# A change to a kernel

A Trainium2 kernel in Tile for eight cores. Each change is traced through the code before it is run; then its result is given, and at the end why.

## The inputs

From the reference program:

~~~python
kernel_name = 'mk_adaln_d1_jaxref_r8_f36996'
_drawn_inputs = setup_float32
def setup_float32(seed: int=0):
    np.random.seed(seed)
    _w = jnp.asarray
    def _L0_attn_setup():
        import jax, jax.numpy as jnp
        import numpy as np
        NH = 16
        key = jax.random.key(0)
        ks = jax.random.split(key, 5)
        B, T, D = (2, 256, 256)
        scale = 0.02
        return {'x': jax.random.normal(ks[0], (B, T, D), dtype=jnp.float32), 'Wq': jax.random.normal(ks[1], (D, D), dtype=jnp.float32) * scale, 'Wk': jax.random.normal(ks[2], (D, D), dtype=jnp.float32) * scale, 'Wv': jax.random.normal(ks[3], (D, D), dtype=jnp.float32) * scale, 'Wo': jax.random.normal(ks[4], (D, D), dtype=jnp.float32) * scale}
    _L0_attn_in = _L0_attn_setup()
    def _L0_ffn_setup():
        import jax, jax.numpy as jnp
        import numpy as np
        TOP_K = 2
        key = jax.random.key(0)
        ks = jax.random.split(key, 5)
        B, S, D, F, E = (2, 128, 256, 512, 8)
        scale_in = 1.0 / np.sqrt(D)
        scale_f = 1.0 / np.sqrt(F)
        return {'hidden_states': jax.random.normal(ks[0], (B, S, D), dtype=jnp.float32), 'gate_w': jax.random.normal(ks[1], (D, E), dtype=jnp.float32) * scale_in, 'w1': jax.random.normal(ks[2], (E, D, F), dtype=jnp.float32) * scale_in, 'w3': jax.random.normal(ks[3], (E, D, F), dtype=jnp.float32) * scale_in, 'w2': jax.random.normal(ks[4], (E, F, D), dtype=jnp.float32) * scale_f}
    _L0_ffn_in = _L0_ffn_setup()
    _L0_c = _w((lambda *s: np.random.randn(*s).astype(np.float32) * 0.05)(4, 256))
    _L0_wmod = _w((lambda *s: np.random.randn(*s).astype(np.float32) * 0.05)(256, 6 * 256) * 256 ** (-0.5))
    _d = {'L0_attn_x': _L0_attn_in['x'], 'L0_attn_Wq': _L0_attn_in['Wq'], 'L0_attn_Wk': _L0_attn_in['Wk'], 'L0_attn_Wv': _L0_attn_in['Wv'], 'L0_attn_Wo': _L0_attn_in['Wo'], 'L0_ffn_gate_w': _L0_ffn_in['gate_w'], 'L0_ffn_w1': _L0_ffn_in['w1'], 'L0_ffn_w3': _L0_ffn_in['w3'], 'L0_ffn_w2': _L0_ffn_in['w2'], 'L0_c': _L0_c, 'L0_wmod': _L0_wmod}
    _x0 = _d['L0_attn_x']
    _d['L0_attn_x'] = jax.random.normal(jax.random.fold_in(jax.random.key(0), 1), (4, 512, 256), dtype=_x0.dtype)
    del _x0
    return _d
def setup_float32(seed=0):
    import zlib
    import numpy as np
    out = dict(_drawn_inputs(seed))
    spreads = {}
    factors = {'L0_attn_Wq': 8.0, 'L0_attn_Wk': 8.0, 'L0_attn_Wv': 8.0, 'L0_attn_Wo': 8.0}
    for name, (base, spread) in spreads.items():
        noise = np.random.default_rng([zlib.crc32(name.encode()), seed]).standard_normal(out[name].shape)
        drawn = base * np.exp(spread * noise) if base else spread * noise
        out[name] = jnp.asarray(drawn.astype(out[name].dtype))
    for name, factor in factors.items():
        out[name] = (out[name] * factor).astype(out[name].dtype)
    return out
def setup_inputs():
    return {k: jnp.asarray(v).astype(jnp.bfloat16) for k, v in setup_float32(0).items()}
~~~

## The kernel

This version passes the check below.

~~~python
import numpy as np
import ml_dtypes
import concourse.bass as bass
from concourse import mybir
F32 = mybir.dt.float32
BF16 = mybir.dt.bfloat16
ACT = mybir.ActivationFunctionType
ALU = mybir.AluOpType
AX = mybir.AxisListType
NE = 8
OV_ENGINES = tuple(mybir.ALL_ENGINES)
CAP = 64
def input_shard_spec():
    return {
        "L0_attn_x": (("core_a", "core_b"), None, None),
        "L0_c": (("core_a", "core_b"), None),
    }
def kernel(tc, ins, outs):
    nc = tc.nc
    x, c = ins["L0_attn_x"], ins["L0_c"]
    wq, wk, wv, wo = (ins["L0_attn_W" + n] for n in "qkvo")
    gw, w1, w3, w2 = (ins["L0_ffn_" + n] for n in ("gate_w", "w1", "w3", "w2"))
    wmod = ins["L0_wmod"]
    out = outs[0]
    p = np.arange(128)
    k32 = np.arange(32)
    cb = np.zeros((128, 456), np.float32)
    cb[:, 0:128] = np.eye(128)
    cb[:, 128:136] = np.arange(8)[None, :]
    cb[:, 136:264] = (p[:, None] < p[None, :])
    cb[:, 264:328] = np.arange(1, 65)[None, :]
    cb[:, 328] = 1.0
    cbt = nc.inline_tensor(cb.astype(ml_dtypes.bfloat16), name="const_bf")
    ce = np.zeros((32, 11, 128), np.float32)
    for g in range(4):
        ce[:, g, :] = (p[None, :] == 32 * g + k32[:, None])
        ce[g, 4, :] = (p // 32 == g)
        ce[g, 5, :] = np.where(p >= 32 * (g + 1), -30000.0, 0.0)
    ce[:, 6, 0:32] = np.where(k32[None, :] > k32[:, None], -30000.0, 0.0)
    ce[:, 6, 32:64] = np.where(k32[None, :] < k32[:, None], -30000.0, 0.0)
    for par in range(2):
        ce[par, 7 + par, :] = -1.0
        ce[par, 9 + par, :] = -1.0
        for g in range(1, 4):
            ce[2 + g, 9 + par, :] = (p // 32 == g)
    cet = nc.inline_tensor(np.tile(ce.reshape(32, 11 * 128), (4, 1)).astype(ml_dtypes.bfloat16), name="const_mask")
    cf = np.zeros((2, 128, 6), np.float32)
    even = ((p // 16) % 2 == 0).astype(np.float32)
    for h in range(2):
        cf[h, :, 0] = 0.25 * even
        cf[h, :, 1] = 0.25 * (1 - even)
        cf[h, :, 2] = h
        cf[h, :, 3] = 1 - h
        cf[h, :, 4] = -30000.0 * (1 - h)
        cf[h, :, 5] = -30000.0 * h
    cft = nc.inline_tensor(cf.reshape(256, 6), name="const_f")
    h = nc.sync.snap(nc.sync.partition_id() % 2)
    ha = nc.scalar.snap(nc.scalar.partition_id() % 2)
    with (
        tc.sbuf_pool(name="sb", bufs=1) as sb,
        tc.sbuf_pool(name="wk", bufs=3) as wkp,
        tc.psum_pool(name="psA", bufs=6) as psA,
        tc.psum_pool(name="psB", bufs=2) as psB,
    ):
        def pa(dt=F32, n=512):
            return psA.tile([128, n], dt, name="pa", tag="a")
        def pb(shape, dt=F32):
            return psB.tile(shape, dt, name="pb", tag="b")
        dz = sb.tile([128, 512], BF16, name="dz")
        nc.vector.memset(dz[:], 0.0)
        def keep_warm(n, cols=512):
            t = pb([128, 512])
            for _ in range(n):
                nc.tensor.matmul(t[:, 0:cols], lhsT=dz[:, 0:128], rhs=dz[:, 0:cols], start=True, stop=True)
        xb = sb.tile([128, 4, 256], BF16, name="xb")
        cbs = sb.tile([128, 456], BF16, name="cbs")
        ces = sb.tile([128, 11, 128], BF16, name="ces")
        cfs = sb.tile([128, 6], F32, name="cfs")
        wn = sb.tile([128, 4, 2, 256], BF16, name="wn")
        cT = sb.tile([128, 2], BF16, name="cT")
        wm = sb.tile([128, 2, 1536], BF16, name="wm")
        gws = sb.tile([128, 2, 8], BF16, name="gws")
        xr = x[0]
        wmr = wmod.rearrange("(k p) n -> p k n", p=128)
        nc.gpsimd.dma_start(out=cbs[:], in_=cbt[:, :])
        nc.sync.dma_start(out=xb[:, 0, :], in_=xr[bass.ds(h * 128, 128), :])
        nc.scalar.dma_start(out=xb[:, 1, :], in_=xr[bass.ds((1 - ha) * 128, 128), :])
        nc.sync.dma_start(out=xb[:, 2, :], in_=xr[bass.ds((3 - h) * 128, 128), :])
        nc.scalar.dma_start(out=xb[:, 3, :], in_=xr[bass.ds((2 - 2 * ha) * 128, 128), :])
        nc.sync.dma_start(out=wn[:, 1], in_=wk.rearrange("(k p) i -> p k i", p=128))
        nc.scalar.dma_start(out=cT[:], in_=c[0, :].rearrange("(k p) -> p k", p=128))
        nc.sync.dma_start(out=wn[:, 0], in_=wq.rearrange("(k p) i -> p k i", p=128))
        nc.scalar.dma_start(out=wm[:, :, 0:512], in_=wmr[:, :, 0:512])
        nc.sync.dma_start(out=cfs[:], in_=cft[bass.ds(h * 128, 128), :])
        nc.sync.dma_start(out=wn[:, 2], in_=wv.rearrange("(k p) i -> p k i", p=128))
        nc.sync.dma_start(out=ces[:].rearrange("p a b -> p (a b)"), in_=cet[:, :])
        nc.gpsimd.dma_start(out=gws[:], in_=gw.rearrange("(k p) e -> p k e", p=128))
        nc.sync.dma_start(out=wm[:, :, 512:1536], in_=wmr[:, :, 512:1536])
        nc.sync.dma_start(out=wn[:, 3], in_=wo.rearrange("(k p) i -> p k i", p=128))
        w1s, w3s, w2s = [], [], []
        for e in range(NE):
            a = sb.tile([128, 2, 512], BF16, name=f"w1_{e}")
            b = sb.tile([128, 2, 512], BF16, name=f"w3_{e}")
            d = sb.tile([128, 4, 256], BF16, name=f"w2_{e}")
            nc.sync.dma_start(out=a[:], in_=w1[e].rearrange("(k p) f -> p k f", p=128))
            nc.sync.dma_start(out=b[:], in_=w3[e].rearrange("(k p) f -> p k f", p=128))
            nc.sync.dma_start(out=d[:], in_=w2[e].rearrange("(k p) f -> p k f", p=128))
            w1s.append(a); w3s.append(b); w2s.append(d)
        ident = cbs[:, 0:128]
        iota8 = cbs[:, 128:136]
        before = cbs[:, 136:264]
        iota64 = cbs[:, 264:328]
        ones1 = cbs[:, 328:329]
        order = tc.manual_schedule(engines={mybir.EngineType.PE, mybir.EngineType.DVE, mybir.EngineType.Activation, mybir.EngineType.Pool})
        order.__enter__()
        keep_warm(11)
        warm = sb.tile([128, 1], F32, name="warm")
        nc.gpsimd.memset(warm[:], 0.0)
        nc.scalar.activation(warm[:], warm[:], ACT.Tanh)
        th = sb.tile([128, 2], F32, name="th")
        sc = sb.tile([128, 2], BF16, name="sc")
        mod = sb.tile([128, 12], F32, name="mod")
        def mod_cols(js):
            modp = pb([128, 12])
            for j in js:
                for k in range(2):
                    nc.tensor.matmul(modp[:, j:j + 1], lhsT=wm[:, k, j * 128:(j + 1) * 128],
                                     rhs=sc[:, k:k + 1], start=(k == 0), stop=(k == 1))
            return modp
        wT = sb.tile([128, 4, 2, 256], BF16, name="wT")
        def wtrans_pe(w, src):
            t = pb([128, 2, 256], BF16)
            for k in range(2):
                for oc in range(2):
                    nc.tensor.transpose(t[:, k, oc * 128:(oc + 1) * 128],
                                        src[:, oc, k * 128:(k + 1) * 128], ident)
            return t
        def wtrans(w, src):
            nc.scalar.copy(wT[:, w], wtrans_pe(w, src)[:])
        Va = sb.tile([128, 4, 16, 17], BF16, name="Va")
        mt = sb.tile([128, 2, 2, 4, 32], BF16, name="mt")
        nc.gpsimd.memset(mt[:], 0.0)
        for g in range(1, 4):
            nc.gpsimd.memset(mt[0:32 * g, :, :, :, 2 + g], -30000.0)
        nc.gpsimd.memset(Va[:], 1.0)
        st = sb.tile([128, 4, 6], F32, name="st")
        mv = sb.tile([128, 4, 2], F32, name="mv")
        rs = sb.tile([128, 4], F32, name="rs")
        mhalf = sb.tile([128, 4], F32, name="mhalf")
        nc.gpsimd.memset(mhalf[:], -0.5)
        xn = sb.tile([128, 4, 256], BF16, name="xn")
        hT = sb.tile([128, 2, 512], BF16, name="hT")
        def rstd(dst, var, n):
            t = wkp.tile([128, n], F32, name="rt", tag=f"rt{n}")
            nc.vector.tensor_scalar(t[:], var, 1e-5, None, ALU.add)
            nc.gpsimd.tensor_tensor(dst, t[:], mhalf[:, 0:n], ALU.pow)
        def stats(i):
            nc.vector.bn_stats(st[:, i, :], xb[:, i, :])
            nc.vector.bn_aggr(mv[:, i, :], st[:, i, :])
        stats(0)
        stats(1)
        stats(2)
        stats(3)
        rstd(rs[:], mv[:, :, 1], 4)
        wtrans(1, wn[:, 1])
        nc.scalar.activation(th[:], cT[:], ACT.Tanh, scale=0.5)
        nc.vector.tensor_scalar(th[:], th[:], 0.5, 0.5, ALU.mult, ALU.add)
        nc.vector.tensor_tensor(sc[:], th[:], cT[:], ALU.mult)
        keep_warm(1)
        wtrans(0, wn[:, 0])
        keep_warm(1)
        modp = mod_cols(range(4))
        nmr = sb.tile([128, 4], F32, name="nmr")
        tps = [pa(BF16, 512) for _ in range(2)]
        nc.vector.scalar_tensor_tensor(nmr[:], mv[:, :, 0], -1.0, rs[:], ALU.mult, ALU.mult)
        nc.scalar.activation(xn[:, 1, :], xb[:, 1, :], ACT.Identity, scale=rs[:, 1:2], bias=nmr[:, 1:2])
        for i in (0, 2, 3):
            nc.vector.tensor_scalar(xn[:, i, :], xb[:, i, :], mv[:, i, 0:1], rs[:, i:i + 1], ALU.subtract, ALU.mult)
        nc.vector.tensor_copy(mod[:, 0:2], modp[:, 0:2])
        nc.vector.tensor_scalar(mod[:, 2:4], modp[:, 2:4], 1.0, None, ALU.add)
        keep_warm(1)
        for i in (0, 2, 1, 3):
            for k in range(2):
                nc.tensor.transpose(tps[k][:, i * 128:(i + 1) * 128], xn[:, i, k * 128:(k + 1) * 128], ident)
        wtrans_v = wtrans_pe(2, wn[:, 2])
        nc.vector.tensor_scalar(hT[:, 0, :], tps[0][:], mod[:, 2:3], mod[:, 0:1], ALU.mult, ALU.add)
        nc.scalar.activation(hT[:, 1, :], tps[1][:], ACT.Identity, scale=mod[:, 3:4], bias=mod[:, 1:2])
        hx = sb.tile([128, 2, 128], BF16, name="hx")
        def make_hx():
            nc.vector.tensor_scalar(hx[:], hT[:, :, 0:128], cfs[:, 2:3], None, ALU.mult)
            nc.vector.scalar_tensor_tensor(hx[:], hT[:, :, 256:384], cfs[:, 3:4], hx[:], ALU.mult, ALU.add)
        ih = sb.tile([128, 2, 128], BF16, name="ih")
        for i in range(2):
            nc.gpsimd.tensor_scalar(ih[:, i], ident, cfs[:, 2 + i:3 + i], None, ALU.mult)
        xc = sb.tile([128, 2, 256], BF16, name="xc")
        for i in range(2):
            nc.gpsimd.tensor_scalar(xc[:, i], xb[:, 2 * i, :], mv[:, 2 * i, 0:1], None, ALU.subtract)
        scb = sb.tile([128, 2, 128], BF16, name="scb")
        nc.gpsimd.tensor_copy(scb[:], sc[:].unsqueeze(2).to_broadcast([128, 2, 128]))
        KT = sb.tile([128, 2, 512], BF16, name="KT")
        Qm = sb.tile([128, 2, 2, 3, 128], BF16, name="Qm")
        Vx = sb.tile([128, 2, 272], BF16, name="Vx")
        mT = sb.tile([128, 2, 3, 128], BF16, name="mT")
        def qkproj(cc):
            kp = pa()
            qp = pa()[:, 0:256].rearrange("p (s t) -> p s t", s=2)
            for k in range(2):
                nc.tensor.matmul(qp, lhsT=wT[:, 0, k, cc * 128:(cc + 1) * 128],
                                 rhs=hT[:, k, :].rearrange("p (a b t) -> p a b t", a=2, b=2)[:, :, 0],
                                 start=(k == 0), stop=(k == 1))
            nc.vector.tensor_scalar(Qm[:, 0, cc, 0:2, :], qp, cfs[:, 0:1], None, ALU.mult)
            nc.vector.tensor_scalar(Qm[:, 1, cc, 0:2, :], qp, cfs[:, 1:2], None, ALU.mult)
            for k in range(2):
                nc.tensor.matmul(kp[:], lhsT=wT[:, 1, k, cc * 128:(cc + 1) * 128], rhs=hT[:, k, :],
                                 start=(k == 0), stop=(k == 1))
            nc.scalar.copy(KT[:, cc], kp[:])
        def qxproj():
            qx = pb([128, 2, 128])
            for cc in range(2):
                for k in range(2):
                    nc.tensor.matmul(qx[:, cc], lhsT=wT[:, 0, k, cc * 128:(cc + 1) * 128], rhs=hx[:, k, :],
                                     start=(k == 0), stop=(k == 1), skip_group_check=True)
            nc.vector.tensor_scalar(Qm[:, 0, :, 2, :], qx[:], cfs[:, 0:1], None, ALU.mult)
            nc.scalar.activation(Qm[:, 1, :, 2, :], qx[:], ACT.Copy, scale=cfs[:, 1:2])
        def vproj():
            for b2 in range(2):
                vp = pa().rearrange("p (b o) -> p b o", b=2)
                for i in range(2):
                    for k in range(2):
                        t0 = (2 * b2 + i) * 128
                        nc.tensor.matmul(vp[:, i, :], lhsT=hT[:, k, t0:t0 + 128], rhs=wT[:, 2, k, :],
                                         start=(k == 0), stop=(k == 1), skip_group_check=True)
                nc.scalar.copy(Va[:, 2 * b2:2 * b2 + 2, :, 0:16], vp.rearrange("p b (h d) -> p b h d", h=16))
        def vxs():
            for sl in range(2):
                nc.gpsimd.tensor_scalar(Vx[:, sl, :], Va[:, 3].rearrange("p h d -> p (h d)"),
                                        cfs[:, 2 + sl:3 + sl], None, ALU.mult)
        def clamp(dst, src, shape, nm):
            m = sb.tile(shape, F32, name=nm + "m")
            s = sb.tile(shape, F32, name=nm + "s")
            g = sb.tile(shape, F32, name=nm + "g")
            nc.gpsimd.tensor_scalar(m[:], src, 0.25, None, ALU.max)
            nc.gpsimd.tensor_scalar(s[:], src, -0.25, None, ALU.min)
            nc.gpsimd.tensor_scalar(g[:], src, 0.0, None, ALU.is_ge)
            nc.gpsimd.tensor_tensor(m[:], m[:], s[:], ALU.subtract)
            nc.gpsimd.tensor_tensor(m[:], m[:], g[:], ALU.mult)
            nc.gpsimd.tensor_tensor(dst, m[:], s[:], ALU.add)
        ga = sb.tile([128, 2], F32, name="ga")
        gb = sb.tile([128, 256], F32, name="gb")
        wog = sb.tile([128, 2, 256], BF16, name="wog")
        sbb = sb.tile([128, 2, 128], BF16, name="sbb")
        ones = sb.tile([128, 128], BF16, name="ones")
        gwc = sb.tile([128, 2, 8], BF16, name="gwc")
        gk = sb.tile([128, 2, 8], F32, name="gk")
        def gate_consts():
            t = pb([128, 2, 8])
            for k in range(2):
                nc.tensor.matmul(t[:, 0], lhsT=ones[:], rhs=gwc[:, k], start=(k == 0), stop=(k == 1), skip_group_check=True)
            for k in range(2):
                nc.tensor.matmul(t[:, 1], lhsT=sbb[:, k], rhs=gws[:, k], start=(k == 0), stop=(k == 1), skip_group_check=True)
            nc.scalar.copy(gk[:], t[:])
        gbraw = sb.tile([128, 256], F32, name="gbraw")
        def mod_rest():
            modp2 = pb([128, 512])
            for j in range(4, 10):
                for k in range(2):
                    nc.tensor.matmul(modp2[:, j:j + 1], lhsT=wm[:, k, j * 128:(j + 1) * 128],
                                     rhs=sc[:, k:k + 1], start=(k == 0), stop=(k == 1), skip_group_check=True)
            for k in range(2):
                nc.tensor.matmul(modp2[:, 256:512], lhsT=scb[:, k, :], rhs=wm[:, k, 1280:1536],
                                 start=(k == 0), stop=(k == 1), skip_group_check=True)
            mr = sb.tile([128, 6], F32, name="mr")
            nc.scalar.copy(mr[:], modp2[:, 4:10])
            nc.scalar.copy(gbraw[:], modp2[:, 256:512])
            nc.gpsimd.tensor_copy(mod[:, 6:8], mr[:, 2:4])
            nc.gpsimd.tensor_scalar(mod[:, 8:10], mr[:, 4:6], 1.0, None, ALU.add)
            nc.gpsimd.memset(ones[:], 1.0)
            nc.gpsimd.tensor_copy(sbb[:], mr[:, 2:4].unsqueeze(2).to_broadcast([128, 2, 128]))
            for k in range(2):
                nc.gpsimd.tensor_scalar(gwc[:, k], gws[:, k], mod[:, 8 + k:9 + k], None, ALU.mult)
            clamp(ga[:], mr[:, 0:2], [128, 2], "ga")
        def wog_make():
            for oc in range(2):
                nc.gpsimd.tensor_scalar(wog[:, oc, :], wn[:, 3, oc, :], ga[:, oc:oc + 1], None, ALU.mult)
        mpa = sb.tile([128, 2, 4, 2], F32, name="mpa")
        mpd = sb.tile([128, 2, 4, 2, 2], F32, name="mpd")
        mpx = sb.tile([128, 2, 4, 2], F32, name="mpx")
        def kblk(r0, cc, kb, n=1):
            return KT[r0:r0 + 32, cc, kb * 128:(kb + n) * 128]
        def mmt(r0, o, l, r, st, sp):
            return lambda: nc.tensor.matmul(o, lhsT=l, rhs=r, start=st, stop=sp, tile_position=(r0, 0),
                                            skip_group_check=True)
        def p1(kind, cc, rp):
            mm = []
            rgs = (2 * rp, 2 * rp + 1)
            bk = {rg: pa() for rg in rgs}
            def score(rg, par, c0, c1, slot, kb, st, sp):
                r0 = 32 * rg
                mm.append(mmt(r0, bk[rg][:, c0:c1], Qm[r0:r0 + 32, par, cc, slot, :],
                              KT[r0:r0 + 32, cc, kb * 128:kb * 128 + c1 - c0], st, sp))
            if kind == "a":
                for par in range(2):
                    for rg in rgs:
                        score(rg, par, par * 256, par * 256 + 256, 1, 0, par == 0, True)
            elif kind == "x":
                for par in range(2):
                    for rg in rgs:
                        score(rg, par, par * 128, par * 128 + 128, 2, 3, par == 0, True)
            else:
                for rg in rgs:
                    r0 = 32 * rg
                    mm.append(mmt(r0, bk[rg][:].rearrange("p (c t) -> p c t", c=4), ces[r0:r0 + 32, 4, :],
                                  ces[r0:r0 + 32, 5, :].unsqueeze(1).to_broadcast([32, 4, 128]), True, False))
                for g in range(4):
                    for rg in rgs:
                        r0 = 32 * rg
                        o = bk[rg][:].rearrange("p (c t) -> p c t", c=4)[:, :, 32 * g:32 * g + 32]
                        mm.append(mmt(r0, o, ces[r0:r0 + 32, g, :],
                                      ces[r0:r0 + 32, 6, 0:32].unsqueeze(1).to_broadcast([32, 4, 32]), False, False))
                for sl in range(2):
                    for par in range(2):
                        for rg in rgs:
                            c0 = (sl * 2 + par) * 128
                            score(rg, par, c0, c0 + 128, sl, 2 * sl, False, True)
            def fin():
                for rg in rgs:
                    if kind == "a":
                        d, n, q = mpa[:, cc, rg], 512, 2
                    elif kind == "x":
                        d, n, q = mpx[:, cc, rg], 256, 2
                    else:
                        d, n, q = mpd[:, cc, rg].rearrange("p a b -> p (a b)"), 512, 4
                    nc.vector.tensor_reduce(d, bk[rg][:, 0:n].rearrange("p (q s) -> p q s", q=q), AX.X, ALU.max)
            return mm, fin
        Ps = {}
        def p2(kind, cc, rp):
            mm = []
            rgs = (2 * rp, 2 * rp + 1)
            bk = {rg: pa() for rg in rgs}
            nb = 1 if kind == "x" else 2
            for b2 in range(nb):
                for rg in rgs:
                    r0 = 32 * rg
                    kb, sl = {"a": (b2, 1), "x": (3, 2), "d": (2 * b2, b2)}[kind]
                    mm.append(mmt(r0, bk[rg][:, b2 * 256:b2 * 256 + 256], KT[r0:r0 + 32, cc, kb * 128:kb * 128 + 128],
                                  Qm[r0:r0 + 32, :, cc, sl, :], b2 == 0, False))
            if kind == "d":
                for g in range(4):
                    for rg in rgs:
                        r0 = 32 * rg
                        o = bk[rg][:].rearrange("p (c t) -> p c t", c=4)[:, :, 32 * g:32 * g + 32]
                        mm.append(mmt(r0, o, ces[r0:r0 + 32, g, :],
                                      ces[r0:r0 + 32, 6, 32:64].unsqueeze(1).to_broadcast([32, 4, 32]), False, False))
            for par in range(2):
                for rg in rgs:
                    r0 = 32 * rg
                    o = bk[rg][:, 0:nb * 256].rearrange("p (a b t) -> p a b t", a=nb, b=2)[:, :, par]
                    if kind == "d":
                        l, r = ces[r0:r0 + 32, 9 + par, :], mT[r0:r0 + 32, cc, 0:2, :]
                    elif kind == "a":
                        l, r = ces[r0:r0 + 32, 7 + par, :], mT[r0:r0 + 32, cc, 1, :].unsqueeze(1).to_broadcast([32, 2, 128])
                    else:
                        l, r = ces[r0:r0 + 32, 7 + par, :], mT[r0:r0 + 32, cc, 2:3, :]
                    mm.append(mmt(r0, o, l, r, False, True))
            def fin():
                for rg in rgs:
                    P = wkp.tile([128, nb * 256], BF16, name="P" + kind, tag="P" + kind, bufs=8)
                    nc.scalar.activation(P[:], bk[rg][:, 0:nb * 256], ACT.Exp)
                    Ps[kind, cc, rg] = P
            return mm, fin
        def run(*units):
            n = max(len(u[0]) for u in units)
            for i in range(n):
                for u in units:
                    for m in u[0][i * len(u[0]) // n:(i + 1) * len(u[0]) // n]:
                        m()
            for u in units:
                u[1]()
        def combine(cc, rp):
            g = slice(2 * rp, 2 * rp + 2)
            mm = wkp.tile([128, 2, 2], F32, name="mm", tag="mm")
            nc.vector.tensor_tensor(mm[:], mpd[:, cc, g, 1, :], mpa[:, cc, g], ALU.max)
            nc.vector.scalar_tensor_tensor(mt[:, cc, 0, g, 0:2], mpx[:, cc, g], cfs[:, 4:5], mpd[:, cc, g, 0, :],
                                           ALU.add, ALU.max)
            nc.vector.scalar_tensor_tensor(mt[:, cc, 1, g, 0:2], mpx[:, cc, g], cfs[:, 5:6], mm[:], ALU.add, ALU.max)
        def mtrans(cc, rp):
            t = pb([128, 3, 128])
            p0 = 64 * rp
            m = [mt[:, cc, sl, 2 * rp:2 * rp + 2].rearrange("p g x -> p (g x)") for sl in range(2)]
            for o, l, r, st_ in ((0, 0, ident, True), (1, 1, ident, False), (2, 0, ih[:, 0], False), (2, 1, ih[:, 1], False)):
                nc.tensor.matmul(t[p0:p0 + 64, o], lhsT=m[l], rhs=r, start=st_, stop=True, skip_group_check=True,
                                 tile_position=(0, p0))
            nc.scalar.copy(mT[p0:p0 + 64, cc], t[p0:p0 + 64])
        Os = {}
        def pv(cc, rp):
            for kind, col, sl, V in (("a", 0, 1, Vf[0]), ("a", 1, 1, Vf[1]), ("d", 0, 0, Vf[0]), ("d", 1, 1, Vf[2]),
                                     ("x", 0, 0, Vx[:, 0, :]), ("x", 0, 1, Vx[:, 1, :])):
                for rg in (2 * rp, 2 * rp + 1):
                    for par in range(2):
                        hd = cc * 8 + rg * 2 + par
                        o = sl * 136 + (rg * 2 + par) * 17
                        n0 = (col * 2 + par) * 128
                        nc.tensor.matmul(Os[cc][:, o:o + 17], lhsT=Ps[kind, cc, rg][:, n0:n0 + 128],
                                         rhs=V[:, hd * 17:(hd + 1) * 17], start=False, stop=kind == "x",
                                         skip_group_check=True)
        def open_o(cc):
            Os[cc] = pb([128, 512])
            nc.tensor.matmul(Os[cc][:], lhsT=dz[:, 0:128], rhs=dz[:], start=True, stop=False, skip_group_check=True)
        def kw(cc, n):
            for _ in range(n):
                nc.tensor.matmul(Os[cc][:, 272:512], lhsT=dz[:, 0:128], rhs=dz[:, 0:240], start=False, stop=False,
                                 skip_group_check=True)
        def rw(cc, rp, n, free=False):
            dst = [pb([128, 512])[:, 0:240] if free else Os[cc][:, 272:512]]
            mm = []
            for _ in range(n):
                for j, o in enumerate(dst):
                    r0 = 32 * (2 * (1 - rp) + j)
                    mm.append(mmt(r0, o, dz[r0:r0 + 32, 0:128], dz[r0:r0 + 32, 0:240], free, free))
            return mm, lambda: None
        def rw2(n):
            mm = []
            dst = [pa(), pa()]
            for _ in range(n):
                for j in range(2):
                    r0 = 32 * j
                    mm.append(mmt(r0, dst[j][:, 0:256], dz[r0:r0 + 32, 0:128], dz[r0:r0 + 32, 0:256], True, True))
            return mm, none
        def kwa(n):
            t = pa()
            for _ in range(n):
                nc.tensor.matmul(t[:], lhsT=dz[:, 0:128], rhs=dz[:], start=True, stop=True)
        def none():
            pass
        zz = sb.tile([128, 2, 256], BF16, name="zz")
        def norm(cc):
            den = wkp.tile([128, 16], F32, name="den", tag="den")
            Ov = Os[cc][:, 0:272].rearrange("p (s h d) -> p s h d", s=2, h=8)
            dv = den[:].rearrange("p (s h) -> p s h", s=2)
            nc.vector.reciprocal(dv, Ov[:, :, :, 16])
            for sl in range(2):
                nc.vector.tensor_tensor(zz[:, sl, cc * 128:(cc + 1) * 128].rearrange("p (h d) -> p h d", h=8),
                                        Ov[:, sl, :, 0:16], dv[:, sl].unsqueeze(2).to_broadcast([128, 8, 16]), ALU.mult)
        Vf = [Va[:, i].rearrange("p h d -> p (h d)") for i in range(4)]
        x2 = sb.tile([128, 2, 256], F32, name="x2")
        mine = sb.tile([128, 2, 256], BF16, name="mine")
        def chain(s):
            def t8(nm, dt=F32, n=8, sh=None):
                return wkp.tile(sh or [128, n], dt, name=nm, tag=nm)
            zT = wkp.tile([128, 2, 128], BF16, name="zT", tag="zT")
            t = pb([128, 2, 128], BF16)
            for k in range(2):
                nc.tensor.transpose(t[:, k, :], zz[:, s, k * 128:(k + 1) * 128], ident)
            if s == 0:
                nc.vector.tensor_copy(zT[:], t[:])
            else:
                nc.scalar.copy(zT[:], t[:])
            yield
            A = pa(n=256)
            B = pa().rearrange("p (k t) -> p k t", k=4)[:, 0:2]
            nc.tensor.matmul(A[:], lhsT=ident, rhs=xb[:, 2 * s, :], start=True, stop=False)
            for k in range(2):
                nc.tensor.matmul(A[:], lhsT=zT[:, k, :], rhs=wT[:, 3, k, :], start=False, stop=(k == 1))
            for d in range(2):
                nc.tensor.matmul(B[:, d], lhsT=xc[:, s, d * 128:(d + 1) * 128], rhs=ident, start=(d == 0), stop=False,
                                 skip_group_check=True)
                for k in range(2):
                    nc.tensor.matmul(B[:, d], lhsT=wT[:, 3, k, d * 128:(d + 1) * 128], rhs=zT[:, k, :], start=False,
                                     stop=(k == 1), skip_group_check=True)
            st2, mv2, rs2, nmean, nmr2 = t8("st2", n=6), t8("mv2", n=2), t8("rs2", n=1), t8("nmean", n=1), t8("nmr2", n=1)
            xn2 = wkp.tile([128, 256], BF16, name="xn2", tag="xn2")
            BT = wkp.tile([128, 2, 128], BF16, name="BT", tag="BT")
            nc.scalar.copy(BT[:], B)
            nc.scalar.copy(x2[:, s, :], A[:])
            yield
            nc.vector.bn_stats(st2[:], A[:])
            nc.vector.bn_aggr(mv2[:], st2[:])
            rstd(rs2[:], mv2[:, 1:2], 1)
            nc.vector.tensor_tensor(nmean[:], mv[:, 2 * s, 0:1], mv2[:, 0:1], ALU.subtract)
            yield
            lp = pb([128, 8])
            for k in range(2):
                nc.tensor.matmul(lp[:], lhsT=BT[:, k, :], rhs=gwc[:, k, :], start=(k == 0), stop=(k == 1))
            yield
            l0, lg, m8, i8f, nm = t8("l0"), t8("lg"), t8("m8"), t8("i8f"), t8("nm", n=1)
            ex, dn, sm = t8("ex"), t8("dn"), t8("sm", n=1)
            i8 = t8("i8", mybir.dt.uint32)
            oh = t8("oh", BF16, sh=[128, 2, 8])
            sel, posm, cmb = t8("sel", BF16), t8("posm", BF16), t8("cmb", BF16)
            G = wkp.tile([128, 8, 64], BF16, name="G", tag="G", bufs=2)
            GW = wkp.tile([128, 8, 64], BF16, name="GW", tag="GW", bufs=2)
            nc.vector.scalar_tensor_tensor(l0[:], gk[:, 0], nmean[:], lp[:], ALU.mult, ALU.add)
            nc.vector.scalar_tensor_tensor(lg[:], l0[:], rs2[:], gk[:, 1], ALU.mult, ALU.add)
            nc.vector.scalar_tensor_tensor(nmr2[:], mv2[:, 0:1], -1.0, rs2[:], ALU.mult, ALU.mult)
            nc.scalar.activation(xn2[:], A[:], ACT.Identity, scale=rs2[:], bias=nmr2[:])
            nc.vector.max(m8[:], lg[:])
            nc.vector.max_index(i8[:], m8[:], lg[:])
            yield
            nc.vector.tensor_copy(i8f[:], i8[:])
            nc.vector.tensor_tensor(oh[:], iota8.unsqueeze(1).to_broadcast([128, 2, 8]),
                                    i8f[:, 0:2].unsqueeze(2).to_broadcast([128, 2, 8]), ALU.is_equal)
            yield
            pp = pb([128, 8])
            for j in range(2):
                nc.tensor.matmul(pp[:], lhsT=before, rhs=oh[:, j], start=(j == 0), stop=(j == 1))
            nc.vector.tensor_tensor(sel[:], oh[:, 0], oh[:, 1], ALU.add)
            nc.vector.scalar_tensor_tensor(posm[:], pp[:], 1.0, sel[:], ALU.add, ALU.mult)
            for hf in range(2):
                nc.vector.tensor_tensor(G[:, 4 * hf:4 * hf + 4], iota64.unsqueeze(1).to_broadcast([128, 4, 64]),
                                        posm[:, 4 * hf:4 * hf + 4].unsqueeze(2).to_broadcast([128, 4, 64]), ALU.is_equal)
            nc.vector.tensor_scalar(ov[:, s], posm[:], CAP + 0.5, None, ALU.is_ge)
            yield
            X = wkp.tile([128, 2, 512], BF16, name="X", tag="X", bufs=2)
            Gf = G[:].rearrange("p e c -> p (e c)")
            GWf = GW[:].rearrange("p e c -> p (e c)")
            GT = wkp.tile([128, 4, 128], BF16, name="GT", tag="GT", bufs=2)
            xg = [pa() for _ in range(2)]
            for hf in range(2):
                c0, c1 = hf * 256, hf * 256 + 256
                for k in range(2):
                    nc.tensor.matmul(xg[hf][:, k * 256:k * 256 + 256], lhsT=xn2[:, k * 128:(k + 1) * 128], rhs=Gf[:, c0:c1],
                                     start=True, stop=True, skip_group_check=True)
            yield
            for hf in range(2):
                c0, c1 = hf * 256, hf * 256 + 256
                nc.vector.tensor_scalar(X[:, 0, c0:c1], xg[hf][:, 0:256], mod[:, 8:9], mod[:, 6:7], ALU.mult, ALU.add)
                nc.scalar.activation(X[:, 1, c0:c1], xg[hf][:, 256:512], ACT.Identity, scale=mod[:, 9:10], bias=mod[:, 7:8])
            XG[s] = (X, GT)
            route[s] = (xn2, posm, cmb)
            yield
            nc.vector.tensor_scalar(nm[:], m8[:, 0:1], -0.5, None, ALU.mult)
            nc.scalar.activation(ex[:], m8[:], ACT.Tanh, bias=nm[:], scale=0.5)
            yield
            nc.vector.tensor_scalar(dn[:], ex[:], -1.0, 1.0, ALU.mult, ALU.add)
            nc.vector.reciprocal(dn[:], dn[:])
            nc.vector.scalar_tensor_tensor(ex[:], ex[:], 1.0, dn[:], ALU.add, ALU.mult)
            nc.vector.tensor_reduce(sm[:], ex[:], AX.X, ALU.add)
            yield
            nc.vector.reciprocal(sm[:], sm[:])
            nc.vector.tensor_scalar(ex[:, 0:2], ex[:, 0:2], sm[:], None, ALU.mult)
            nc.vector.tensor_scalar(cmb[:], oh[:, 0], ex[:, 0:1], None, ALU.mult)
            nc.vector.scalar_tensor_tensor(cmb[:], oh[:, 1], ex[:, 1:2], cmb[:], ALU.mult, ALU.add)
            nc.gpsimd.tensor_tensor(GW[:], G[:], cmb[:].unsqueeze(2).to_broadcast([128, 8, 64]), ALU.mult)
            yield
            gt = pb([128, 4, 128], BF16)
            for pr in range(4):
                nc.tensor.transpose(gt[:, pr], GWf[:, pr * 128:(pr + 1) * 128], ident)
            nc.scalar.copy(GT[:], gt[:])
        XG = {}
        route = {}
        ov = sb.tile([128, 2, 8], BF16, name="ov")
        cnt = sb.tile([1, 2], mybir.dt.int32, name="cnt")
        cnte = sb.tile([1, 8], F32, name="cnte")
        cnt8 = sb.tile([1, 8], F32, name="cnt8")
        worst = sb.tile([1, 8], mybir.dt.uint32, name="worst")
        fl = []
        def flag():
            fl.append(pb([128, 16]))
            nc.tensor.matmul(fl[0][0:1, :], lhsT=ones1, rhs=ov[:].rearrange("p s e -> p (s e)"), start=True, stop=True)
        def count():
            nc.vector.tensor_reduce(cnt[0:1, 0:1], fl[0][0:1, :], AX.X, ALU.max)
            nc.vector.tensor_reduce(cnte[:], fl[0][0:1, :].rearrange("p (s e) -> p e s", s=2), AX.X, ALU.max)
        def load_flag():
            return nc.values_load(cnt[0:1, 0:1], min_val=0, max_val=128, engines=OV_ENGINES)
        def overflow(n):
            cov = sb.tile([128, 2, 8], F32, name="cov")
            with tc.If(n > 0):
                nc.vector.max(cnt8[:], cnte[:])
                nc.vector.max_index(worst[:], cnt8[:], cnte[:])
                nc.vector.tensor_scalar(cnte[:], cnte[:], 0.5, None, ALU.is_ge)
                nc.vector.tensor_reduce(cnt8[0:1, 0:1], cnte[:], AX.X, ALU.add)
                nc.vector.tensor_copy(cnt[0:1, 1:2], cnt8[0:1, 0:1])
                hT2 = sb.tile([128, 2, 2, 128], BF16, name="hT2")
                for s in range(2):
                    nc.vector.tensor_tensor(cov[:, s], ov[:, s], route[s][2][:], ALU.mult)
                    t = pb([128, 2, 128], BF16)
                    for k in range(2):
                        nc.tensor.transpose(t[:, k], route[s][0][:, k * 128:(k + 1) * 128], ident)
                        nc.vector.tensor_scalar(hT2[:, s, k], t[:, k], mod[:, 8 + k:9 + k], mod[:, 6 + k:7 + k],
                                                ALU.mult, ALU.add)
                wa = sb.tile([128, 2, 2, 512], BF16, name="wa")
                wb = sb.tile([128, 4, 256], BF16, name="wb")
                m = nc.values_load(cnt[0:1, 1:2], min_val=0, max_val=NE)
                with tc.For_i(0, m) as i:
                    e = nc.values_load(worst[0:1, bass.ds(i, 1)], min_val=0, max_val=NE - 1)
                    for j, w in enumerate((w1, w3)):
                        nc.sync.dma_start(out=wa[:, j], in_=w[bass.ds(e, 1)].rearrange("o (k p) f -> p (o k) f", p=128))
                    nc.sync.dma_start(out=wb[:], in_=w2[bass.ds(e, 1)].rearrange("o (k p) f -> p (o k) f", p=128))
                    for s in range(2):
                        gu = [pa().rearrange("p (f t) -> p f t", f=4) for _ in range(2)]
                        for i in range(2):
                            for f in range(4):
                                for k in range(2):
                                    nc.tensor.matmul(gu[i][:, f], lhsT=wa[:, i, k, f * 128:(f + 1) * 128], rhs=hT2[:, s, k],
                                                     start=(k == 0), stop=(k == 1), skip_group_check=True)
                        sg = wkp.tile([128, 4, 128], BF16, name="sgo", tag="sgo", bufs=1)
                        nc.scalar.activation(sg[:], gu[0], ACT.Silu)
                        nc.vector.tensor_tensor(sg[:], gu[1], sg[:], ALU.mult)
                        yp = pa(n=256)
                        for f in range(4):
                            nc.tensor.matmul(yp[:], lhsT=sg[:, f], rhs=wb[:, f], start=(f == 0), stop=(f == 3))
                        yo = wkp.tile([128, 256], F32, name="yo", tag="yo", bufs=1)
                        nc.vector.tensor_tensor(yo[:], yp[:], gb[:], ALU.mult)
                        nc.vector.scalar_tensor_tensor(x2[:, s, :], yo[:], cov[:, s, bass.ds(e, 1)], x2[:, s, :],
                                                       ALU.mult, ALU.add)
        def ffn(s):
            X, GT = XG[s]
            hids = []
            ys = []
            def down(pr):
                yp = pa(n=256)
                for f in range(4):
                    for i in range(2):
                        nc.tensor.matmul(yp[64 * i:64 * i + 64, :], lhsT=hids[pr][:, i, f, :],
                                         rhs=w2s[2 * pr + i][:, f, :], start=(f == 0), stop=(f == 3),
                                         tile_position=(0, 64 * i), skip_group_check=True)
                y = wkp.tile([128, 256], BF16, name="y", tag="y", bufs=8)
                nc.scalar.copy(y[:], yp[:])
                ys.append(y)
            def up(e):
                pr, i = divmod(e, 2)
                if i == 0:
                    hids.append(wkp.tile([128, 2, 4, 64], BF16, name="hid", tag="hid", bufs=8))
                hid = hids[pr]
                gu = pa().rearrange("p (w f c) -> p w f c", w=2, f=4)
                for w, ws in ((0, w1s[e]), (1, w3s[e])):
                    for f in range(4):
                        for k in range(2):
                            nc.tensor.matmul(gu[:, w, f], lhsT=ws[:, k, f * 128:(f + 1) * 128],
                                             rhs=X[:, k, e * 64:(e + 1) * 64], start=(k == 0), stop=(k == 1),
                                             skip_group_check=True)
                sg = wkp.tile([128, 4, 64], BF16, name="sg", tag="sg", bufs=8)
                nc.scalar.activation(sg[:], gu[:, 0], ACT.Silu)
                nc.vector.tensor_tensor(hid[:, i], gu[:, 1], sg[:], ALU.mult)
            def scatter():
                acc = pb([128, 256])
                for pr in range(4):
                    nc.tensor.matmul(acc[:], lhsT=GT[:, pr], rhs=ys[pr][:], start=(pr == 0), stop=(pr == 3))
                ag = wkp.tile([128, 256], F32, name="ag", tag="ag")
                nc.vector.tensor_tensor(ag[:], acc[:], gb[:], ALU.mult)
                return lambda: nc.vector.tensor_tensor(mine[:, s, :], ag[:], x2[:, s, :], ALU.add)
            return up, down, scatter
        qkproj(0)
        qkproj(1)
        mod_rest()
        make_hx()
        nc.scalar.copy(wT[:, 2], wtrans_v[:])
        qs = [(0, 0), (0, 1), (1, 0), (1, 1)]
        run(p1("a", *qs[0]))
        qxproj()
        run(p1("d", *qs[0]))
        vproj()
        vxs()
        wog_make()
        clamp(gb[:], gbraw[:], [128, 256], "gb")
        run(p1("x", *qs[0]))
        gate_consts()
        open_o(0)
        nxt = p1("a", *qs[1])
        run((nxt[0], none))
        px = ([], none)
        for i in range(1, 4):
            q, pq = qs[i], qs[i - 1]
            combine(*pq)
            nxt[1]()
            kw(0, 6 if i == 1 else 2)
            mtrans(*pq)
            px[1]()
            run(p1("d", *q), rw(0, q[1], 6))
            if i == 1:
                kw(0, 2)
            run(p1("x", *q), p2("a", *pq))
            if i == 1:
                kw(0, 4)
            else:
                pv(*qs[i - 2])
            run(p2("d", *pq), rw(0, pq[1], 6, True))
            px = p2("x", *pq)
            if i < 3:
                nxt = p1("a", *qs[i + 1])
                run((px[0], none), (nxt[0], none))
            else:
                run((px[0], none))
        combine(*qs[3])
        norm(0)
        kwa(2)
        mtrans(*qs[3])
        px[1]()
        kwa(1)
        open_o(1)
        run(p2("a", *qs[3]), rw2(4))
        run(p2("d", *qs[3]), rw2(4))
        run(p2("x", *qs[3]), rw2(2))
        pv(*qs[2])
        wtrans(3, wog[:])
        nc.scalar.activation(warm[:], warm[:], ACT.Silu)
        kw(1, 2)
        pv(*qs[3])
        norm(1)
        def store(s):
            every = sb.tile([128, 8, 256], BF16, name=f"every{s}")
            with tc.collective(replica_groups=[list(range(8))], shared_outs=[every[:]], sems=1) as cc:
                (recv,) = cc.sems
                cc.remote_dma_broadcast_einops(every[:], mine[:, s], remote_sem=recv, repeat="R p f -> S p R f")
                cc.wait_inc(recv, 16, acquire=[every[:]])
            ev = every[:].rearrange("p (b h) d -> p b h d", h=2)
            for hh in range(2):
                r0 = hh * 128 if s == 0 else (3 - hh) * 128
                nc.sync.dma_start(out=out[:, r0:r0 + 128, :].rearrange("b p d -> p b d"), in_=ev[:, :, hh, :])
        h0, h1 = chain(0), chain(1)
        def step(h, n=1):
            for _ in range(n):
                next(h, None)
        keep_warm(2)
        step(h0)
        step(h1)
        step(h0, 5)
        step(h0)
        step(h1)
        keep_warm(2)
        step(h0)
        step(h1, 2)
        keep_warm(2)
        step(h0, 2)
        keep_warm(1)
        step(h1, 2)
        step(h0)
        up, down, scat = ffn(0)
        up(0)
        step(h1)
        up(1)
        step(h0)
        up(2)
        step(h0)
        up(3)
        up(4)
        step(h1)
        flag()
        down(0)
        down(1)
        step(h1)
        up(5)
        count()
        step(h1)
        up(6)
        up(7)
        step(h0)
        step(h1)
        up1, down1, scat1 = ffn(1)
        nov = load_flag()
        up1(0)
        up1(1)
        down(2)
        down(3)
        step(h1)
        up1(2)
        up1(3)
        fin = scat()
        overflow(nov)
        fin()
        store(0)
        up1(4)
        down1(0)
        down1(1)
        step(h1)
        up1(5)
        up1(6)
        up1(7)
        down1(2)
        keep_warm(1)
        down1(3)
        scat1()()
        order.__exit__(None, None, None)
        store(1)
~~~

## The check

Each version is built for the chip and then run in the instruction-level simulator with its race detector on. The run must end, and the outputs must be finite and agree with the reference within bounds. A version can fail by a data race, a semaphore race, a deadlock, NaN or inf, wrong values, a read of memory that it has not written, or a refusal by the build. The simulator fills memory that was never written with NaN and refuses most reads of bytes that still belong to an earlier tile. Tile gives a tile its slot at its first write; tiles of one tag take their slots in the order in which the code first writes them, while other ready work may be reordered; a deadlock over slots is found when the kernel is built. The race detector takes semaphore waits and drains, with what follows from them, as order. Queue order serves between TensorE's matmuls and transposes, except in the row-tile case below; on another engine it does not order a compute instruction's write after an earlier compute instruction's read, whatever the distance. It also counts as data races, when nothing orders them, two engines on one PSUM bank and 32-partition quadrant, reads included; two matmuls from different row tiles of one tiling mode into one bank and quadrant; and two Pool instructions in which different Q7 cores both read or both write the same 16 partitions, the cores being counted from each operand's start partition. A wait on an engine's compute instruction covers its earlier compute instructions. Most reads of SBUF or PSUM bytes last written under another tensor's name are refused, padding included.

## Change 1, to the kernel above

~~~diff
--- before.py
+++ after.py
@@ -151,9 +151,7 @@
         xn = sb.tile([128, 4, 256], BF16, name="xn")
         hT = sb.tile([128, 2, 512], BF16, name="hT")
         def rstd(dst, var, n):
-            t = wkp.tile([128, n], F32, name="rt", tag=f"rt{n}")
-            nc.vector.tensor_scalar(t[:], var, 1e-5, None, ALU.add)
-            nc.gpsimd.tensor_tensor(dst, t[:], mhalf[:, 0:n], ALU.pow)
+            nc.gpsimd.tensor_scalar(dst, var, 1e-5, -0.5, ALU.add, ALU.pow)
         def stats(i):
             nc.vector.bn_stats(st[:, i, :], xb[:, i, :])
             nc.vector.bn_aggr(mv[:, i, :], st[:, i, :])
@@ -471,9 +469,9 @@
             xn2 = wkp.tile([128, 256], BF16, name="xn2", tag="xn2")
             BT = wkp.tile([128, 2, 128], BF16, name="BT", tag="BT")
             nc.scalar.copy(BT[:], B)
+            yield
+            nc.vector.bn_stats(st2[:], A[:])
             nc.scalar.copy(x2[:, s, :], A[:])
-            yield
-            nc.vector.bn_stats(st2[:], A[:])
             nc.vector.bn_aggr(mv2[:], st2[:])
             rstd(rs2[:], mv2[:, 1:2], 1)
             nc.vector.tensor_tensor(nmean[:], mv[:, 2 * s, 0:1], mv2[:, 0:1], ALU.subtract)
@@ -515,16 +513,11 @@
             GWf = GW[:].rearrange("p e c -> p (e c)")
             GT = wkp.tile([128, 4, 128], BF16, name="GT", tag="GT", bufs=2)
             xg = [pa() for _ in range(2)]
-            for hf in range(2):
-                c0, c1 = hf * 256, hf * 256 + 256
-                for k in range(2):
-                    nc.tensor.matmul(xg[hf][:, k * 256:k * 256 + 256], lhsT=xn2[:, k * 128:(k + 1) * 128], rhs=Gf[:, c0:c1],
-                                     start=True, stop=True, skip_group_check=True)
-            yield
-            for hf in range(2):
-                c0, c1 = hf * 256, hf * 256 + 256
-                nc.vector.tensor_scalar(X[:, 0, c0:c1], xg[hf][:, 0:256], mod[:, 8:9], mod[:, 6:7], ALU.mult, ALU.add)
-                nc.scalar.activation(X[:, 1, c0:c1], xg[hf][:, 256:512], ACT.Identity, scale=mod[:, 9:10], bias=mod[:, 7:8])
+            for k in range(2):
+                nc.tensor.matmul(xg[k][:], lhsT=xn2[:, k * 128:(k + 1) * 128], rhs=Gf, start=True, stop=True)
+            yield
+            nc.vector.tensor_scalar(X[:, 0], xg[0][:], mod[:, 8:9], mod[:, 6:7], ALU.mult, ALU.add)
+            nc.scalar.activation(X[:, 1], xg[1][:], ACT.Identity, scale=mod[:, 9:10], bias=mod[:, 7:8])
             XG[s] = (X, GT)
             route[s] = (xn2, posm, cmb)
             yield
@@ -715,14 +708,14 @@
         step(h0)
         step(h1)
         step(h0, 5)
-        step(h0)
+        keep_warm(1)
         step(h1)
         keep_warm(2)
         step(h0)
         step(h1, 2)
         keep_warm(2)
         step(h0, 2)
-        keep_warm(1)
+        keep_warm(3)
         step(h1, 2)
         step(h0)
         up, down, scat = ffn(0)
~~~

### Trace

1. Hunks in order.
- `rstd`: the DVE add of 1e-5 plus the Pool `tensor_tensor` power become one Pool `tensor_scalar` with `ALU.add, ALU.pow`. Tags `rt4` and `rt1` disappear; `mhalf` keeps only its memset.
- `chain`, second and third segments: the yield now follows the `BT` copy. `nc.scalar.copy(x2[:, s, :], A[:])` moves behind it and behind `bn_stats` (psA bank of `A`, tile `x2`).
- `chain`, xg: four 256-column matmuls become two of 512 columns, `xg[k]` instead of `xg[hf]`. The two DVE and two ACT evacuations become one each.
- Step list: one `step(h0)` becomes `keep_warm(1)`, and a later `keep_warm(1)` becomes `keep_warm(3)` (psB tag `b`).

2. `rstd` shapes. The first call has dst `rs[:]`, [128,4] F32, and var `mv[:, :, 1]`, [128,4] F32 with step 2. In the chain dst is `rs2[:]` and var is `mv2[:, 1:2]`, both [128,1]. All operands are in SBUF, which Pool may touch. `mv` is filled by the four `stats(i)` calls before the first call, and `mv2` by `bn_aggr` just above the second. The value is (var + 1e-5)^-0.5, which is what the two old instructions computed.

3. Is the power legal there? The removed Pool instruction already used `ALU.pow`, and `rstd` callers already reach Pool with the same dst. The two-operation immediate form on Pool is new: other Pool `tensor_scalar` calls pass `None` as the second scalar. The Trainium skill does not say which ALU operations a Pool `tensor_scalar` takes with an immediate. This is a small residual risk of a refusal, with no line against it.

4. Ordering around `rstd`. Pool now waits directly on DVE's `bn_aggr` instead of DVE's add. In the chain, `nmean` reads `mv2` on DVE as a second reader, so there is no conflict. The Pool instruction sits in the same place in the Pool order, after the memsets; its input comes from earlier DVE instructions, and none of these waits for later Pool work. Each Q7 core reads and writes its own 16 partitions from start 0 in both old and new form. The removed temporary had no other reader. `mhalf` is written and never read, which harms no one. No cycle arises.

5. The `x2` copy. `A` is written by three matmuls in segment 2. Its readers are now `bn_stats` (DVE), the `x2` copy (ACT) and `xn2` (ACT, segment 5). Do DVE and ACT meet in one bank? They are accesses to the same tensor `A`, and the language serializes same-bank pairs of two engines within a tensor. The former pair was the same two accesses in the other order. `x2` is next read in `overflow` and in the lambda from `scatter`, both after segment 3 of each chain. Closed by `nc.vector.tensor_tensor(mine[:, s, :], ag[:], x2[:, s, :], ALU.add)` being far later.

6. Could the delayed copy deadlock? For h1, segment 2 is written, then `keep_warm(2)`, then h0 segment 7, then h1 segment 3. DVE reaches h1's `bn_stats` after h0's `posm`, `G` and `ov`. These need `pp` from PE, which comes after h1's `A` and `B` matmuls. Those matmuls need `zT` of h1 (ACT, segment 1) and two psA slots. h0's `A` is released by `xn2` in segment 5, already issued, and its `B` by the `BT` copy. The ACT copy waits only for that DVE work. No arrow points back.

7. xg arithmetic. `xg[k]` is `pa()`, [128,512] F32, 2048 bytes, exactly one bank, and a matmul's moving operand may have 512 columns. lhsT `xn2[:, k*128:(k+1)*128]` is [128,128] bf16; `Gf` is [128,512] bf16. Output row is feature k*128+p, column is e*64+c. Formerly k=0 of half hf lay in `xg[hf][:, 0:256]` and went to `X[:, 0, c0:c1]` with `mod` columns 8 and 6; now `X[:, 0]` takes `xg[0][:]` with the same columns. For k=1, `X[:, 1]` takes `xg[1][:]` with 9 and 7. The mapping is identical. Each bank has one matmul with `start=True, stop=True`, so no partial sum survives to be lost.

8. Bank sharing at evacuation: DVE reads `xg[0]` and ACT reads `xg[1]`, two live tiles and so two banks. Formerly both engines shared each bank. `G` is complete before the matmul, since both `hf` halves are written in segment 7.

9. Segment counts. The chain has 12 yields and 13 segments before and after. With the new list h0 runs: 1; 2 to 6; 7 (after `keep_warm(2)`); 8 and 9; 10; then `ffn(0)`. Is `XG[0]` set? It is set in segment 9, and h0 has run 10. `X` is evacuated in that segment too, so `up(0)` reads written bytes.

10. The remaining h0 steps: 11 after `up(1)`, 12 after `up(2)`, 13 after `up(7)`. Segment 13 writes `GT`. Is it before `scat()`? Yes: that last `step(h0)` was a no-op `next(h, None)` formerly (fourteenth) and now is exactly the thirteenth. `fin = scat()` follows several steps later, so `GT[:, pr]` is written. There is no slack, but none is needed.

11. h1 is unchanged: 1; 2; 3 and 4; 5 and 6; 7 after `up(0)`; 8 after `up(4)`; 9; 10; 11; 12 before `scat()`; 13 after `down1(1)`. `flag()` reads `ov[:]` for both s; `ov[:, 1]` comes in segment 7, with eight run. `ffn(1)` needs segment 9, with eleven run. `overflow` reads `route[s][2]`, the `cmb` tiles: h0's segment 12 and h1's segment 12 both precede it.

12. psB slots, two of them. `lp` of h1 lives from segment 4 to `l0` in segment 5. In between lie `keep_warm(2)` and `keep_warm(3)`, two tiles, as formerly. If the second must wait for the slot of `lp`, the release is DVE's `l0`, whose inputs `gk`, `nmean` and `lp` are all earlier than that tile. The DVE work ahead of it is h0's X evacuation, fed by PE matmuls before `keep_warm(3)`. It resolves.

13. The moved `gt` of h0. The tag order is now `fl[0]`, then `gt`, then the tiles of `overflow`, then so on; `acc` of `scat()` is written before `overflow`. `fl[0]` is released by `count()`, issued before `step(h0)`. `gt` is released by the ACT copy, which needs only PE transposes of `GW`, made by Pool in segment 12 from `cmb`. No slot is held across a later need.

14. psA at the tightest new spot: `A` of h1 live, plus `xg[0]` and `xg[1]` of h0, three of six. Then h1 segment 5 frees `A`, and each `up` and `down` takes one and frees it by SiLU and multiply or by the `y` copy. At h1's segment 8, `xg` follows `up(4)`, and its evacuation is in segment 9 after `down(0)` and `down(1)`: two `xg` plus two `yp`, within six. Work tiles: `ex`, `dn`, `sm`, `nm` and `cmb` have three buffers for two chains, first-written h0 before h1; `GT` has two. SBUF use only shrinks.

15. Weighing. Values, layouts and segment positions agree. The riskiest new access is the read of `GT` of h0 in `scat()`, with no spare step left; it is closed by the `step(h0)` between `up(7)` and `step(h1)`, which runs segment 13. The one open point is Pool's two-immediate form with `pow`. The forecast is a pass.

Verdict before the run: it passes the check (chance of passing: 88 in 100).

### Result

The version was refused by the build.

~~~text
AssertionError: tensor_scalar on nc.gpsimd: op0=add and op1=pow must each be one of bypass, add, subtract, mult, max, min, is_equal, is_gt, is_ge, is_le, is_lt, the Pool engine's TENSOR_SCALAR op set (neuron-cc: NCC_IXCG966 "Instruction engine check failed (Pool)"; a bit-vector op pair is a Vector-engine-only form there, NCC_IBIR766). not_equal and the bit-vector ops run on nc.vector.tensor_scalar; divide, pow, mod and abs_max on neither engine's tensor_scalar
~~~

## Trying a fix

Steps 3 and 15 left this open: op1=pow in `rstd`'s merged `nc.gpsimd.tensor_scalar` lies outside Pool's listed set; the form with two immediates is not the fault. The power needs `tensor_tensor` with `mhalf`, the add may stay on Pool. Other printed Pool `tensor_scalar` calls use listed operations only.

~~~diff
--- before.py
+++ after.py
@@ -152,5 +152,7 @@
         hT = sb.tile([128, 2, 512], BF16, name="hT")
         def rstd(dst, var, n):
-            nc.gpsimd.tensor_scalar(dst, var, 1e-5, -0.5, ALU.add, ALU.pow)
+            t = wkp.tile([128, n], F32, name="rt", tag=f"rt{n}")
+            nc.gpsimd.tensor_scalar(t[:], var, 1e-5, None, ALU.add)
+            nc.gpsimd.tensor_tensor(dst, t[:], mhalf[:, 0:n], ALU.pow)
         def stats(i):
             nc.vector.bn_stats(st[:, i, :], xb[:, i, :])
~~~

The add is in Pool's listed set, and the power returns to the `tensor_tensor` form that passed before. DVE still sheds the add. Each Q7 core reads back only its own partitions of `t`, and Tile orders the pair. The small `rt4` and `rt1` tiles fitted before. The refusal could have hidden a fault in the moved `x2` copy, the wide `xg` banks or the later `gt`, but slots and segment counts hold, so a pass is likely. Chance of passing: 90 in 100.

The patched version passed the check.

The run confirms that the patched `rstd` builds and, with the other hunks beside it, passes the check; the patched version was not run on a chip. The patch cures the fault for the check and keeps the addition off DVE. It gives up the single instruction: the temporary `t` and the read of `mhalf` return. The addition could equally stand on `nc.vector`, as before the change. No run tested a hunk alone.

## Why change 1 failed

The rule comes from the message: each of the two operations of a Pool `tensor_scalar` must belong to the set of that instruction. The message also excludes the power from `tensor_scalar` on VectorE, so moving the merged line there would not help. Shapes, memory and dependencies play no part.

Before the change the lines were protected because the power ran as a Pool `tensor_tensor`, with its exponent read from a tile filled with -0.5.

On a chip. The build refuses this version, so no program exists and nothing reaches a chip.

The trace in hindsight. Step 3 reached the deciding operation and did not settle it. It noted that `ALU.pow` stood in the removed Pool instruction and that "other Pool `tensor_scalar` calls pass `None` as the second scalar", then called the form "a small residual risk". It weighed the presence of `pow` in one Pool instruction as support for another, although the operation set belongs to the instruction form.

The printed code held a hint: the passing kernel spent a tile, `mhalf`, and a separate instruction to supply a constant exponent, where an immediate would have saved both. Its Pool `tensor_scalar` calls use only max, min, is_ge, subtract, mult and add. That was evidence, not proof; the list itself appears only in the message.

Step 15 called the `GT` read the riskiest access and left the `pow` form as an open point while still forecasting a pass. Step 10's count holds: the old list gave h0 fourteen steps for thirteen segments, the new one thirteen. The patched version keeps the other hunks and passes, which supports steps 5 to 14 as far as the check goes.

To carry over. When a change writes or merges a `tensor_scalar`, check each of its ALU operations against the set of that instruction form on its engine. `pow` being accepted in a Pool `tensor_tensor` shows nothing about `tensor_scalar`.
